# A change to a kernel

A Trainium2 kernel in raw Bass for eight cores. Each change is traced through the code before it is run; then its result is given, and at the end why.

## The inputs

From the reference program:

~~~python
kernel_name = 'mk_sandwich_d2_jaxref_1024_3e81e3'
~~~

The reference program's inputs, by name, type and shape, before any split over the cores:

~~~text
L0_attn_x: float32 [8, 4096, 1024]
L0_attn_gamma: float32 [1024]
L0_attn_w_qkv: float32 [3072, 1024]
L0_attn_w_out: float32 [1024, 1024]
L0_ffn_rhs: float32 [1024, 1024]
L1_attn_gamma: float32 [1024]
L1_attn_w_qkv: float32 [3072, 1024]
L1_attn_w_out: float32 [1024, 1024]
L1_ffn_qweights: int32 [6, 1024, 1024]
L1_ffn_scales: float32 [6, 1024, 64]
L1_ffn_biases: float32 [6, 1024]
L1_ffn_lora_a: float32 [6, 32, 1024]
L1_ffn_lora_b: float32 [6, 1024, 32]
L1_ffn_ln_gamma: float32 [3, 1024]
L1_ffn_ln_beta: float32 [3, 1024]
~~~

## The kernel

This version passes the check below. Parts that the changes do not touch are left out, as marked.

~~~python
import numpy as np
import ml_dtypes
import concourse.bass as bass
import concourse.mybir as mybir
from concourse.bass_utils import run_bass_kernel_spmd
F32 = mybir.dt.float32
BF16 = mybir.dt.bfloat16
I32 = mybir.dt.int32
AF = mybir.ActivationFunctionType
ALU = mybir.AluOpType
AX = mybir.AxisListType
BF = ml_dtypes.bfloat16
SEQ = 4096
D = 1024
NT = SEQ // 128
NQ = SEQ // 512
H = 8
DH = 128
NF = D // 128
SCALE_ATTN = float(DH) ** -0.5
C1 = float(np.sqrt(128.0))
MAGIC = 12582912.0
# ... lines 23 to 25 left out
class Prog:
# ... lines 27 to 33 left out
        self.xnT_free = [0, 0]
# ... lines 35 to 62 left out
    def c(self, name):
        return self.counts.get(name, 0)
    def add(self, eng, fn, waits=(), inc=None, dma=False, chain=True):
# ... lines 66 to 72 left out
        ws = [(s, v) for (s, v) in waits if s is not None and v > 0]
        for s, _ in ws:
            self.sem(s)
        self.steps.append((eng, fn, ws, out[:1], dma, chain))
        for extra in out[1:]:
            self.steps.append((eng, _nop, [], [extra], False, True))
        return self.counts[incs[0]] if incs else 0
    def barrier(self):
        ws = [(s, self.c(s)) for s in self.counts if self.c(s) > 0]
        for eng in self.ENGINES:
            self.add(eng, _nop, waits=ws)
    def emit(self):
        steps = self.steps
        with self.nc.Block() as block:
            for eng_name in self.ENGINES:
                def mk(name):
                    def f(eng):
                        hw = {}
                        own = {}
                        for (e, fn, waits, incs, dma, chain) in steps:
# ... lines 93 to 95 left out
                            if name != "tensor" and chain:
                                for (s, v) in own.items():
                                    if v > hw.get(s, 0):
                                        pend.append((s, v))
                                        hw[s] = v
                            for (s, v) in waits:
                                if v > hw.get(s, 0):
# ... lines 103 to 110 left out
                            for (s, a) in incs:
                                inst.then_inc(self.sems[s], a)
                                if not dma:
                                    own[s] = own.get(s, 0) + a
                    return f
                getattr(block, eng_name)(mk(eng_name))
class Mem:
# ... lines 118 to 137 left out
    def _at(self, name, shape, dtype, alias=None, sub=0):
        esize = {F32: 4, BF16: 2, I32: 4}[dtype]
# ... lines 140 to 148 left out
def emit_consts(p, M, io):
    nc = p.nc
    idb = nc.inline_tensor(np.eye(128, dtype=BF), "identb_c")
    p.add("sync", lambda e: e.dma_start(out=M.ident_bf[:], in_=idb.ap()),
          inc="dc", dma=True)
    p.add("vector", lambda e: e.memset(M.ones_col[:], 1.0), inc="vc")
    p.add("vector", lambda e: e.memset(M.onesK1[:], 1.0), inc="vc")
    p.add("vector", lambda e: e.memset(M.ones128[:], 1.0), inc="vc")
    p.add("vector", lambda e: e.memset(M.epscol[:], 1e-5), inc="vc")
    for key, dst in (("gcols", M.gcol), ("lgcols", M.lgcol), ("lbcols", M.lbcol),
                     ("bcols", M.bcol)):
        if key in io:
            p.add("sync", lambda e, ap=io[key], dst=dst: e.dma_start(out=dst[:], in_=ap),
# ... lines 162 to 164 left out
def engine_queues(p):
    def PE(fn, *waits, inc=False):
        p.add("tensor", fn, waits=[w for w in waits if w], inc="mm" if inc else None)
        return ("mm", p.c("mm"))
    def DV(fn, *waits):
        return ("ve", p.add("vector", fn, waits=[w for w in waits if w], inc="ve"))
    def AC(fn, *waits):
        return ("ae", p.add("scalar", fn, waits=[w for w in waits if w], inc="ae", chain=False))
    def GP(fn, *waits):
        return ("ge", p.add("gpsimd", fn, waits=[w for w in waits if w], inc="ge"))
    def DMA(out, in_, sem, *waits):
        v = p.add("sync", lambda e: e.dma_start(out=out, in_=in_),
                  waits=[w for w in waits if w], inc=sem, dma=True, chain=False)
        return (sem, v)
    return PE, DV, AC, GP, DMA
def rsqrt_eps(DV, var, y, vh, t, *waits):
    DV(lambda e: e.tensor_scalar(vh, var, 1e-5, -0.5, ALU.add, ALU.mult), *waits)
    DV(lambda e: e.tensor_scalar(y.bitcast(I32), vh.bitcast(I32), -0.5, 519526879.0,
                                 ALU.mult, ALU.add))
    for _ in range(3):
        DV(lambda e: e.scalar_tensor_tensor(t, y, y, vh, ALU.mult, ALU.mult))
        tok = DV(lambda e: e.tensor_scalar(y, t, 1.5, y, ALU.add, ALU.mult))
    return tok
def quantise_rhs(p, M, S, io, free):
    rhsT, rhs, rrow, rq = io["rhsT"], io["rhs"], io["rrow"], io["rq"]
    PE, DV, AC, GP, DMA = engine_queues(p)
    rb_free = None
    for o in range(NF):
        for hf in (0, 1):
            d = DMA(S.rb[:], rhsT[o * 128:(o + 1) * 128, hf * 512:(hf + 1) * 512], "rb", rb_free, *free)
            yield
            dst = S.rmx[:, o:o + 1] if hf == 0 else S.rin[:, o:o + 1]
            rb_free = DV(lambda e, dst=dst: e.tensor_reduce(dst, S.rb[:], AX.X, ALU.max,
                                                            apply_absolute_value=True), d)
    DV(lambda e: e.tensor_max(S.rmx[:], S.rmx[:], S.rin[:]))
    DV(lambda e: e.tensor_scalar(S.rsc[:], S.rmx[:], 1e-12, 1.0 / 127.0, ALU.max, ALU.mult))
    d = DV(lambda e: e.reciprocal(S.rin[:], S.rsc[:]))
    for k, c in ((0, S.rsc), (1, S.rin)):
        st = ("rr", p.add("sync", lambda e, k=k, c=c: e.dma_start(
            out=rrow[k].rearrange("(o p) -> p o", p=128), in_=c[:], allow_slow_non_contiguous=True),
            waits=[d], inc="rr", dma=True, chain=False))
    yield
    ri_in = DMA(S.ri[:], rrow[1:2, :].broadcast_to([128, D]), "ri", st, *free)
    q_free = rb_free
    for j in range(NF):
        for cols in (slice(0, 512), slice(512, 1024)):
            d = DMA(S.rb[:], rhs[j * 128:(j + 1) * 128, cols], "rb", rb_free)
            yield
            g = GP(lambda e, cols=cols: e.tensor_mul(S.rb[:], S.rb[:], S.ri[:, cols]),
                   d, ri_in)
            yield
            rb_free = DV(lambda e: e.tensor_scalar(S.rq[:], S.rb[:], MAGIC, -MAGIC, ALU.add,
                                                   ALU.add), g, q_free)
            q_free = DMA(rq[j][:, cols], S.rq[:], "rq", rb_free)
def fold_weights(p, M, S, io):
    qwT, scT, laN, lbT, wfold = (io[k] for k in ("qwT", "scT", "laN", "lbT", "wfold"))
    PE, DV, AC, GP, DMA = engine_queues(p)
# ... lines 222 to 225 left out
    def load_lora(i):
        lora_in[i] = [DMA(stg[k], src[i].rearrange("r (a b) -> r a b", b=256), f"fl{k}", stg_free)
                      for k, src in ((0, laN), (1, lbT))]
    q_free, s_free, o_free = [None] * 2, [None] * 2, [None] * 2
    q_in, mul = {}, {}
# ... lines 231 to 233 left out
    def load_q(n):
        i, j, s = n // NF, n % NF, n % 2
        q_in[n] = (DMA(S.fqi[:, s, :], qwT[i, j * 128:(j + 1) * 128, :], f"fq{s}", q_free[s]),
                   DMA(S.fsc[:, s, :], scT[i, 8 * j:8 * j + 8, :].unsqueeze(1).broadcast_to([8, 16, D]),
                       f"fs{s}", s_free[s]))
    def dequant(n):
        s = n % 2
        d1, d2 = q_in[n]
        qf = S.fqf[:, s, :]
        a = AC(lambda e: e.activation(qf, S.fqi[:, s, :], AF.Identity, bias=S.neg1[:],
                                      scale=1.0 / 7.5), d1, neg1_ok)
        s_free[s] = mul[n] = GP(lambda e: e.tensor_mul(qf, qf, S.fsc[:, s, :]), a, d2)
    def fold(n):
# ... lines 247 to 255 left out
        qf, out = S.fqf[:, s, :], S.fo[:, s, :]
        for hf in (0, 1):
# ... lines 258 to 261 left out
        if i % 2 == 0:
            lora_free = DV(lambda e: e.scalar_tensor_tensor(
                qf, LORA[:], 1.0, qf, ALU.mult, ALU.add, accum_out=S.fws[:, 0:1]), t, mul[n])
            DV(lambda e: e.tensor_scalar(S.fws[:, 1:2], S.fws[:, 0:1], 1.0 / D, None, ALU.mult))
            d = DV(lambda e: e.tensor_scalar(out, qf, S.fws[:, 1:2], None, ALU.subtract), o_free[s])
        else:
            d = lora_free = DV(lambda e: e.tensor_add(out, LORA[:], qf), t, mul[n], o_free[s])
        q_free[s] = d
        o_free[s] = DMA(wfold[i][:, j, :], out, f"fo{s}", d)
    lora_ok = None
    load_q(0)
    load_q(1)
    for _ in range(4):
        yield None
    for n in range(6 * NF):
# ... lines 277 to 279 left out
        if n + 2 < 6 * NF:
            load_q(n + 2)
        yield stg_free
def centre_biases(p, M, S, io, free):
    PE, DV, AC, GP, DMA = engine_queues(p)
    rb_free = None
    for i in range(3):
        for hf in (0, 1):
            d = DMA(S.rb[:], io["brow"][2 * i:2 * i + 1, hf * 512:(hf + 1) * 512].broadcast_to([128, 512]),
                    "rb", rb_free, *free)
            yield
            rb_free = DV(lambda e, hf=hf: e.reduce_sum(S.fws[:, hf:hf + 1], S.rb[:], axis=AX.X), d)
        DV(lambda e: e.tensor_add(S.fws[:, 0:1], S.fws[:, 0:1], S.fws[:, 1:2]))
        DV(lambda e: e.tensor_scalar(S.fws[:, 1:2], S.fws[:, 0:1], 1.0 / D, None, ALU.mult))
        DV(lambda e, i=i: e.tensor_scalar(M.bc[:, i, :], M.bcol[:, 2 * i, :], S.fws[:, 1:2], None,
                                          ALU.subtract), ("dc", p.dc))
class AttnMem:
    def __init__(self, nc, base):
        off = (base + 31) & ~31
        self.end = nc.sbuf_top
        self.at = {}
        def put(name, shape, dt, at=None):
            nonlocal off
            size = int(np.prod(shape[1:])) * {F32: 4, BF16: 2, I32: 4}[dt]
            o = off if at is None else at
            t = nc.alloc_sbuf_tensor_at("s_" + name, shape, dt, offset=o)
            if at is None:
                off += (size + 31) & ~31
            assert o + size <= self.end, (name, o + size, self.end)
            self.at[name] = o
            return t, o
        self.kT, okT = put("kT", [128, 8, 4096], BF16)
        self.v, ov = put("v", [128, 32, 1024], BF16)
        self.bst, _ = put("bst", [128, 2, 2, 6], F32)
        self.mv, _ = put("mv", [128, 2, 2], F32)
        self.r8, _ = put("r8", [128, 4], F32)
        self.y8, _ = put("y8", [128, 4], F32)
        self.t8, _ = put("t8", [128, 4], F32)
        self.cf, _ = put("cf", [128, 2, 2], F32)
        self.kmax, _ = put("kmax", [128, 8, 8], F32)
        self.qmax, _ = put("qmax", [128, 8, 8], F32)
        self.negM, _ = put("negM", [128, 8, 8], F32)
        self.gq, _ = put("gq", [128, 8], F32)
        self.sel, _ = put("sel", [128, 2, 128], BF16)
        self.rmx, _ = put("rmx", [128, 8], F32)
        self.rsc, _ = put("rsc", [128, 8], F32)
        self.rin, _ = put("rin", [128, 8], F32)
        self.eps, _ = put("eps", [128, 32], F32)
        self.fws, _ = put("fws", [128, 2], F32)
        self.neg1, _ = put("neg1", [128, 1], F32)
        self.wk, owk = put("wk", [128, 8, 1024], BF16)
        self.wq, owq = put("wq", [128, 8, 1024], BF16)
        self.wv, owv = put("wv", [128, 8, 1024], BF16)
        self.xnT, oxn = put("xnT", [128, 2, 8, 512], BF16)
        self.qst, oq = put("qst", [128, 8, 512], BF16)
        self.x, ox = put("x", [128, 3, 1024], F32)
        self.prep, opr = put("prep", [128, 2, 1024], BF16)
        self.sq, _ = put("sq", [128, 4, 512], BF16)
# ... lines 338 to 355 stand in the diff
        self.y, _ = put("y", [128, 2, 1024], F32, at=opr)
        self.rcp, _ = put("rcp", [128, 2, 512], F32, at=owv)
        self.hi, _ = put("hi", [128, 512], BF16, at=owv + 4096)
        self.lo, _ = put("lo", [128, 512], BF16, at=owv + 5120)
        self.qb, _ = put("qb", [128, 1024], BF16, at=owv + 6144)
        pc = owv + 11264
        self.pst, _ = put("pst", [128, 2, 6], F32, at=pc)
        self.pmv, _ = put("pmv", [128, 2, 2], F32, at=pc + 64)
        self.pc, _ = put("pc", [128, 2, 8], F32, at=pc + 96)
def emit_attn(p, M, S, io, layer, made=None, side=None, side_A=None, q1=None, ahead=None):
    x_src, x_dst = io["x_src"], io["x_dst"]
    wqkvT, woutT, qspill = io["wqkvT"], io["woutT"], io["qspill"]
    gc = M.gcol[:, layer, :]
    PE, DV, AC, GP, DMA = engine_queues(p)
# ... lines 370 to 372 left out
    gq_ok = DV(lambda e: e.tensor_scalar(S.gq[:], gc, SCALE_ATTN, None, ALU.mult), ("dc", p.dc))
    x_free = [None, None, None]
    x_in = {}
    def load_x(t):
        b = t % 3
        x_in[t] = DMA(S.x[:, b, :], x_src[t * 128:(t + 1) * 128, :], f"sx{b}", x_free[b])
    prep_free = [None, None]
    pb_free = [None, None]
    xnT_free = [None, None]
    applied = {}
    def prep_stats(t0):
        for i in (0, 1):
            xs = S.x[:, (t0 + i) % 3, :]
            for hf in (0, 1):
                DV(lambda e, xs=xs, i=i, hf=hf: e.bn_stats(
                    S.bst[:, i, hf, :], xs[:, hf * 512:(hf + 1) * 512]), x_in[t0 + i])
            d = DV(lambda e, i=i: e.bn_aggr(S.mv[:, i, :], S.bst[:, i, :, :]))
        r8, y8, cf = S.r8, S.y8, S.cf
        AC(lambda e: e.activation(r8[:, 0:2], S.mv[:, :, 1], AF.Sqrt), d)
        a = AC(lambda e: e.activation(r8[:, 2:4], S.mv[:, :, 1], AF.Sqrt, bias=M.epscol[:]), d,
# ... lines 393 to 395 left out
        DV(lambda e: e.tensor_scalar(r8[:, 0:2], r8[:, 0:2], 32.0, 1e-12, ALU.mult, ALU.max))
        DV(lambda e: e.reciprocal(r8[:, 0:2], r8[:, 0:2]))
        DV(lambda e: e.scalar_tensor_tensor(cf[:, :, 1], r8[:, 0:2], 32.0, y8[:, 0:2], ALU.mult,
                                            ALU.mult))
        for i in (0, 1):
            t, b = t0 + i, (t0 + i) % 3
            tok = DV(lambda e, i=i, b=b: e.tensor_scalar(
                S.prep[:, i, :], S.x[:, b, :], S.mv[:, i, 0:1], cf[:, i, 1:2],
                ALU.subtract, ALU.mult), prep_free[i])
            x_free[b] = tok
            applied[t] = tok
            if t + 3 < NT:
                load_x(t + 3)
    xn_ready = {}
    def transposes(t):
        C, i, s = t // 4, t % 2, (t // 4) % 2
# ... lines 412 to 415 left out
        prep_free[i] = tok
        ev = DV(lambda e, t=t, i=i, s=s: e.tensor_copy(
            S.xnT[:, s, :, (t % 4) * 128:(t % 4 + 1) * 128], M.pb[i][:]), tok, xnT_free[s])
        pb_free[i] = ev
        xn_ready[C] = ev
    w_in = {}
    def stage(m, fi):
        return S.wst[m * 8 + fi if m * 8 + fi < 20 else m * 8 + fi - 20]
    def load_w(m, off, tiles, *waits):
        for fi in tiles:
            w_in[m, fi] = DMA(stage(m, fi)[:], wqkvT[fi * 128:(fi + 1) * 128, off:off + D],
                              f"sw{m}{fi}", *waits)
    def cast_w(m, fi, eng):
        wb, g = ((S.wk, gc), (S.wq, S.gq), (S.wv, gc))[m]
        src = stage(m, fi)
        if eng == "v":
            tok = DV(lambda e: e.tensor_scalar(wb[:, fi, :], src[:], g[:, fi:fi + 1], None, ALU.mult),
                     w_in[m, fi], gq_ok)
        elif eng == "a":
            tok = AC(lambda e: e.activation(wb[:, fi, :], src[:], AF.Copy, scale=g[:, fi:fi + 1]),
                     w_in[m, fi], gq_ok)
        else:
            tok = GP(lambda e: e.tensor_scalar(wb[:, fi, :], src[:], g[:, fi:fi + 1], 0.0, ALU.mult,
                                               ALU.add), w_in[m, fi], gq_ok)
# ... lines 440 to 452 left out
        for fi in range(NF):
# ... lines 454 to 456 left out
    extra = side_A(p, M, S, io) if side_A else iter(())
    kt_free = None
    cast_all = []
    grp_free = [None] * 4
    nrm_free = [None, None]
    sq_free = [None] * 4
# ... lines 463 to 469 stand in the diff
        xn = made[C] if made else S.xnT[:, s]
        sq_tok = {}
        qe = None
        def norm(i):
            nonlocal nn
            b = nn % 2
            mv = PE(lambda e, i=i, b=b: e.matmul(pf[4 + b], M.ones128[:], S.sq[:, i % 4, :],
                                                 start=True, stop=True, skip_group_check=True),
                    sq_tok[i], nrm_free[b], ("vc", p.vc), inc=True)
            sq_free[i % 4] = mv
            dst = S.kmax if i < 8 else S.qmax
            nrm_free[b] = DV(lambda e, i=i, b=b, C=C: e.reduce_max(
                dst[:, i % 8, C:C + 1], pf[4 + b], axis=AX.X), mv)
            nn += 1
        for g in range(24):
# ... lines 485 to 488 left out
            for fi in range(NF):
# ... lines 490 to 493 left out
                else:
                    tt, hf = o // 2, o % 2
                    fn = lambda e, b=b, fi=fi, tt=tt, hf=hf, xn=xn: e.matmul(
                        pf[b], xn[:, fi, tt * 128:(tt + 1) * 128],
# ... lines 498 to 500 left out
            if g < 8:
                ev = AC(lambda e, o=o, b=b, C=C: e.activation(
                    S.kT[:, o, C * 512:(C + 1) * 512], pf[b], AF.Copy), tok, kt_free if C == NQ - 1 else None,
                    *(cast_all if C else ()))
                sq_tok[g] = GP(lambda e, o=o, C=C: e.tensor_mul(
                    S.sq[:, o % 4, :], S.kT[:, o, C * 512:(C + 1) * 512],
                    S.kT[:, o, C * 512:(C + 1) * 512]), ev, sq_free[g % 4])
                k_last = ev
            elif g < 16:
                ev = AC(lambda e, o=o, b=b: e.activation(S.qst[:, o, :], pf[b], AF.Copy),
                        tok, q_stored)
                sq_tok[g] = GP(lambda e, o=o: e.tensor_mul(
                    S.sq[:, o % 4, :], S.qst[:, o, :], S.qst[:, o, :]), ev, sq_free[g % 4])
                qe = ev
            else:
                ev = DV(lambda e, o=o, b=b, C=C: e.tensor_copy(
                    S.v[:, C * 4 + o // 2, (o % 2) * 512:(o % 2 + 1) * 512], pf[b]),
                    tok, *(cast_all if C else ()))
                v_last = ev
            grp_free[b] = ev
            if made is None and C == 0 and g < 16:
                cast_w(1 + g // 8, g % 8, "ag"[g % 2] if g < 8 else "vg"[g % 2])
                cast_all = [x for w in w_ok for x in w.items()]
            if g % 2 == 0 or g == 23:
                kt_free = next(extra, kt_free)
            if 3 <= g < 19:
                norm(g - 3)
# ... lines 528 to 533 stand in the diff
                    prep_stats(t)
                elif g == 8:
                    transposes(t)
                elif g == 9:
                    transposes(t + 1)
                elif g == 10:
                    prep_stats(t + 2)
# ... lines 541 to 543 left out
                    transposes(t + 3)
        xnT_free[s] = tok
    for _ in extra:
        pass
    if side_A:
        done = [(s, p.c(s)) for s in ("ve", "fo0", "fo1")]
        for eng in ("sync", "vector", "gpsimd"):
# ... lines 551 to 576 stand in the diff
    PO = [M.pb32[0][:], M.pb32[1][:]]
    st = {"rs": nrm_free[0], "misc": nrm_free[1], "hl": None}
    s_free = [(grp_free[0], grp_free[1]), (grp_free[2], grp_free[3])]
    po_free = [pb_free[0], pb_free[1]]
    rcp_free = [None, None]
    probs_free = [q_stored, q_stored, q_stored, q_stored]
    feat_free = [wo_ok, wo_ok]
# ... lines 584 to 592 left out
    def emit_S(i):
        qt, h, pr = steps[i]
        b = i % 2
        for n, (kc, q0, c0) in enumerate(pieces(qt, pr)):
            s_tok[i] = PE(lambda e, kc=kc, q0=q0, c0=c0, b=b, h=h, qt=qt: e.matmul(
                PS[b][:, c0:c0 + 512 - q0], S.kT[:, h, kc * 128:(kc + 1) * 128],
                S.q[:, qt % 2, h, q0:512], start=True, stop=True, skip_group_check=True),
                *((q_in[qt], k_last, *s_free[b]) if n == 0 else ()), inc=(n == 1))
        last_S[qt] = s_tok[i]
    def emit_exp(i):
        qt, h, pr = steps[i]
        b, w, sl = i % 2, width(qt, pr), i % 4
        tok = AC(lambda e, b=b, w=w, sl=sl, h=h, qt=qt: e.activation(
            S.probs[:, sl, 0:w], PS[b][:, 0:w], AF.Exp, bias=S.negM[:, h, qt:qt + 1], scale=1.0),
            s_tok[i], negM_ok, probs_free[sl])
        s_free[b] = (tok,)
        if pr >= 2 * qt:
            step = 512 if pr == 2 * qt else 256
            view = S.probs[:, sl, 0:2 * step].rearrange("p (a b) -> p a b", b=step)[:, :, 0:128]
            tok = GP(lambda e, view=view: e.affine_select(
                view, view, [[0, 2], [1, 128]], ALU.is_ge, 0.0, base=0, channel_multiplier=-1), tok)
        return tok
    def emit_AV(i, ready):
        qt, h, pr = steps[i]
        po, sl = PO[h % 2], i % 4
        n = 2 * qt + 2
        for k, (kc, q0, c0) in enumerate(pieces(qt, pr)):
            first, last = (pr == 0 and k == 0), (pr == n - 1 and k == 1)
            tok = PE(lambda e, kc=kc, q0=q0, c0=c0, sl=sl, h=h, po=po, first=first, last=last: e.matmul(
                po[:, q0:512], S.v[:, kc, h * 128:(h + 1) * 128], S.probs[:, sl, c0:c0 + 512 - q0],
                start=first, stop=last, skip_group_check=True),
                *((ready, v_last, po_free[h % 2]) if k == 0 else ()), inc=last)
        return tok
    def emit_RS(i, toks):
        qt, h, pr = steps[i]
        for k, (kc, q0, c0) in enumerate(pieces(qt, pr - 1) + pieces(qt, pr)):
            sl = (i - 1 + k // 2) % 4
            if qt == 0:
                out, ones = RS[:, q0:512], M.ones128[:]
                first = k == 0
            else:
                out, ones = RS[32 * k:32 * k + 32, q0:512], M.ones128[:, 0:32]
                first = pr == 1
            tok = PE(lambda e, out=out, ones=ones, sl=sl, c0=c0, q0=q0, first=first, pr=pr, qt=qt: e.matmul(
                out, ones, S.probs[:, sl, c0:c0 + 512 - q0], start=first,
                stop=(pr == 2 * qt + 1), skip_group_check=True),
                *((st["rs"], *toks) if k == 0 else ()), inc=(k == 3))
        probs_free[(i - 1) % 4] = probs_free[i % 4] = tok
        return tok
# ... lines 642 to 648 stand in the diff
            w = S.sel[:, 1 if qt == 0 else 0, :]
            PE(lambda e: e.matmul(MISC, w, hi, start=True, stop=False, skip_group_check=True),
               d, st["misc"], sel_ok)
            st["tot", k] = st["hl"] = PE(lambda e: e.matmul(
                MISC, w, lo, start=False, stop=True, skip_group_check=True), inc=True)
            st["misc"] = None
        def divide():
            l = st["misc"] = AC(lambda e: e.activation(S.rcp[:, k, :], MISC, AF.Ln), st["tot", k],
                                po_free[k], A_mm)
            r = AC(lambda e: e.activation(S.rcp[:, k, :], S.rcp[:, k, :], AF.Exp, scale=-1.0), l)
            f = DV(lambda e: e.tensor_mul(S.feat[:, qt % 2, h, :], PO[k], S.rcp[:, k, :]),
                   av, feat_free[qt % 2], r)
            po_free[k] = f
            st["feat", qt] = f
# ... lines 663 to 669 stand in the diff
        xb_in[t] = DMA(S.x[:, b, :], x_src[t * 128:(t + 1) * 128, :], f"sx{b}", xb_free[b], x_free_A[b])
    for t in range(3):
        load_xb(t)
    def out_group(qt, n):
        tt, hf = n // 2, n % 2
        t, ys = qt * 4 + tt, tt % 2
        for fi in range(NF):
            tok = PE(lambda e, fi=fi, tt=tt, hf=hf: e.matmul(
                MISC, S.feat[:, qt % 2, fi, tt * 128:(tt + 1) * 128],
                S.wo[:, fi, hf * 512:(hf + 1) * 512], start=(fi == 0), stop=(fi == NF - 1),
                skip_group_check=True),
                *((st["feat", qt], st["misc"], wo_ok) if fi == 0 else ()), inc=(fi == NF - 1))
        feat_free[qt % 2] = tok
        DV(lambda e: e.bn_stats(S.bst[:, tt % 2, hf, :], MISC), tok)
        st["misc"] = DV(lambda e: e.tensor_copy(S.y[:, ys, hf * 512:(hf + 1) * 512], MISC), y_free[ys])
        if hf == 1:
# ... lines 686 to 693 stand in the diff
        later.sort(key=lambda v: v[0])
    def run_later(upto):
        while later and later[0][0] <= upto:
            later.pop(0)[2]()
    def may_start(qt, n):
        return n % 2 == 0 or all(v[1] > qt * 4 + n // 2 - 3 for v in later)
    def aggregate(t):
        return DV(lambda e: e.bn_aggr(S.mv[:, t % 2, :], S.bst[:, t % 2, :, :]), st.get(("r", t % 2)))
    def rsqrt(out, tmp, var, tok):
        l = AC(lambda e: e.activation(tmp, var, AF.Ln, bias=M.epscol[:]), tok, ("vc", p.vc))
        return AC(lambda e: e.activation(out, tmp, AF.Exp, scale=-0.5), l)
    def scale_of(t, ag):
        i = t % 2
        st["r", i] = rsqrt(S.y8[:, i:i + 1], S.t8[:, i:i + 1], S.mv[:, i, 1:2], ag)
    def residual(t, src):
        i, b = t % 2, t % 3
        st["x", i] = r = DV(lambda e: e.scalar_tensor_tensor(
            S.x[:, b, :], src, S.y8[:, i:i + 1], S.x[:, b, :], ALU.mult, ALU.add), xb_in[t],
            st["r", i])
# ... lines 713 to 719 stand in the diff
        xs = S.x[:, b, :]
        def stats():
# ... lines 722 to 745 stand in the diff
            t, P = qt * 4 + tt, M.ps2[tt % 2]
            for hf in (0, 1):
                for fi in range(NF):
                    tok = PE(lambda e, fi=fi, tt=tt, hf=hf, P=P: e.matmul(
                        P[:, hf * 512:(hf + 1) * 512], S.feat[:, qt % 2, fi, tt * 128:(tt + 1) * 128],
                        S.wo[:, fi, hf * 512:(hf + 1) * 512], start=(fi == 0), stop=(fi == NF - 1),
                        skip_group_check=True),
                        *((st["feat", qt], *s_free[tt % 2], wo_ok) if fi == 0 else ()),
                        inc=(fi == NF - 1))
                DV(lambda e, hf=hf, P=P, tt=tt: e.bn_stats(S.bst[:, tt % 2, hf, :],
                                                           P[:, hf * 512:(hf + 1) * 512]), tok)
            scale_of(t, aggregate(t))
            if rest:
                for f in rest:
                    f()
# ... lines 761 to 768 stand in the diff
    N = len(steps)
    more = side(p, M, S, io, (A_mm, wo_ok)) if side else iter(())
    emit_S(0)
    emit_S(1)
    ready = {}
    todo = []
    out_q = []
    next_out = now = 0
    for i in range(N):
        qt, h, pr = steps[i]
# ... lines 779 to 782 left out
        if pr == 0 and h == 0:
            if qt > 0 and qt + 1 < NQ:
                q_free[(qt + 1) % 2] = last_S[qt - 1]
                load_q(qt + 1)
        av = emit_AV(i, ready[i])
        if pr % 2 == 1:
            rs = emit_RS(i, [ready[i - 1], ready[i]])
        while todo and todo[0][0] <= i:
            todo.pop(0)[1]()
        if pr == 2 * qt + 1:
            totals, divide = head_end(qt, h, av, rs)
# ... lines 794 to 797 left out
        if ahead and qt == NQ - 1 and h == 6 and pr == 0:
            for _ in more:
                pass
            ahead.send(last_S[qt - 1])
        run_later(i)
        if out_q and i >= next_out and st["misc"] and may_start(*out_q[0]):
            per = max(1, (2 * qt + 2) * H // 9)
            assert out_q[0][0] == qt - 1
            out_group(*out_q.pop(0))
            next_out = (next_out if next_out > i - per else i) + per
    for _, f in todo:
        f()
    assert not out_q
    run_later(now + 18)
# ... lines 812 to 818 stand in the diff
        def put(name, shape, dt, at):
            return nc.alloc_sbuf_tensor_at("m_" + name, shape, dt, offset=at)
        k = S.at["kT"]
        self.x = put("x", [128, 10, 1024], F32, k)
        self.y = put("y", [128, 2, 1024], F32, k + 49152)
        self.rs = put("rs", [128, 1024], F32, k + 57344)
# ... lines 825 to 831 left out
            return t
        self.bs2, self.mv2 = col("bs2", [128, 2, 6]), col("mv2", [128, 2, 2])
        self.sum, self.ssq = col("sum", [128, 2, 2]), col("ssq", [128, 2])
        self.m1, self.v1, self.s1 = [col(n, [128, 2]) for n in ("m1", "v1", "s1")]
        self.r1, self.nb1 = col("r1", [128, 2]), col("nb1", [128, 2])
        self.sv, self.sve, self.l2 = [col(n, [128, 2]) for n in ("sv", "sve", "l2")]
# ... lines 838 to 844 stand in the diff
    x_src, x_dst, wqkvT = io["x_src"], io["x_dst"], io["wqkvT"]
    PE, DV, AC, GP, DMA = engine_queues(p)
    ident = M.ident_bf[:]
    TRQ = M.pb
    TRX = [b.bitcast(BF16).rearrange("p (a b) -> p a b", b=128) for b in M.pf[4:6]]
    NB = NT // 2
    x_in, q_tok, qT_tok, y_tok, x2_tok, xn_tok, rdy = {}, {}, {}, {}, {}, {}, {}
    def X(t):
        return Z.x[:, t % 10, :]
    def load_x(t):
        x_in[t] = DMA(X(t), x_src[t * 128:(t + 1) * 128, :], f"mx{t % 10}", F["x"][t % 10],
                      F["xs"][t % 10], hand["x"][t])
    def load_q(t):
        q_tok[t] = DMA(Z.q[:, t % 4, :], io["q1"][t], f"mq{t % 4}", F["q"][t % 4],
                        hand["q"][t])
    free = yield
    w_ok = [DMA(Z.w[:, 0:4, :], io["rq"][0:4].rearrange("j p o -> p j o"), "mw0", free,
                ("rq", p.c("rq")))]
    hand = yield
    F = {"x": [hand["S"]] * 10, "xs": [None] * 10, "q": [hand["AV"]] * 4}
    for t in range(4):
        load_q(t)
    w_ok.append(DMA(Z.w[:, 4:8, :], io["rq"][4:8].rearrange("j p o -> p j o"), "mw1", hand["S"]))
    rs_ok = DMA(Z.rs[:], io["rrow"][0:1, :].broadcast_to([128, D]), "mr", hand["S"], ("rr", p.c("rr")))
    for t in range(10):
        load_x(t)
    after = yield
    F.update({"y": [None] * 2, "qT": [None] * 2, "trq": list(after["po"]),
              "trx": [after["rs"], after["misc"]], "ps": list(after["ps"]), "prep": [None] * 2,
              "st": list(after["xb"])})
    gc = M.gcol[:, 1, :]
    gq_ok = DV(lambda e: e.tensor_scalar(S.gq[:], gc, SCALE_ATTN, None, ALU.mult), ("dc", p.dc))
    wlist = [(m, fi) for m in range(3) for fi in range(NF)]
    w_in = {}
    def load_w(n):
# ... lines 880 to 892 stand in the diff
        i = t % 2
        for j in range(NF):
            tok = PE(lambda e, j=j: e.transpose(TRQ[i][:, j, :], Z.q[:, t % 4, j * 128:(j + 1) * 128],
                                                ident),
                     *((q_tok[t], F["trq"][i], ("dc", p.dc)) if j == 0 else ()), inc=(j == NF - 1))
        F["q"][t % 4] = tok
        if t + 4 < NT:
            load_q(t + 4)
# ... lines 901 to 903 left out
    def G(t):
        i = t % 2
        for hf in (0, 1):
            for j in range(NF):
                tok = PE(lambda e, j=j, hf=hf: e.matmul(
                    M.ps2[i][:, hf * 512:(hf + 1) * 512], Z.qT[:, i, j, :],
                    Z.w[:, j, hf * 512:(hf + 1) * 512], start=(j == 0), stop=(j == NF - 1)),
                    *((qT_tok[t], *w_ok, F["ps"][i]) if j == 0 else ()), inc=(j == NF - 1))
        F["qT"][i] = g_tok[t] = tok
    def Y(t):
        i = t % 2
        y = F["ps"][i] = DV(lambda e: e.scalar_tensor_tensor(
            Z.y[:, i, :], M.ps2[i][:], 1.0, Z.rs[:], ALU.mult, ALU.mult,
            accum_out=Z.sum[:, 0, i:i + 1]), g_tok[t], rs_ok, F["y"][i])
        y_tok[t] = rdy["jk"] = AC(lambda e: e.activation(
            Z.junk[:], Z.y[:, i, :], AF.Square, accum_out=Z.ssq[:, i:i + 1]), y, rdy.get("e1"),
            rdy.get("jk"))
    def E1(n):
        DV(lambda e: e.tensor_scalar(Z.m1[:], Z.sum[:, 0, :], 1.0 / D, None, ALU.mult))
        DV(lambda e: e.tensor_mul(Z.v1[:], Z.m1[:], Z.m1[:]))
        DV(lambda e: e.scalar_tensor_tensor(Z.v1[:], Z.ssq[:], 1.0 / D, Z.v1[:], ALU.mult,
                                            ALU.subtract), y_tok[2 * n + 1])
        d = rdy["e1"] = DV(lambda e: e.tensor_add(Z.v1[:], Z.v1[:], S.eps[:, 2 * n:2 * n + 2]))
        rdy["s1"] = AC(lambda e: e.activation(Z.s1[:], Z.v1[:], AF.Sqrt), d)
    def E2(n):
        DV(lambda e: e.reciprocal(Z.r1[:], Z.s1[:]), rdy["s1"], rdy.get("z"))
        d = DV(lambda e: e.scalar_tensor_tensor(Z.nb1[:], Z.m1[:], -1.0, Z.r1[:], ALU.mult, ALU.mult))
        for i in (0, 1):
            t = 2 * n + i
            a = rdy["z"] = AC(lambda e, i=i: e.activation(
                Z.y[:, i, :], Z.y[:, i, :], AF.Identity, bias=Z.nb1[:, i:i + 1],
                scale=Z.r1[:, i:i + 1]), d)
            x2_tok[t] = F["y"][i] = GP(lambda e, t=t, i=i: e.tensor_add(X(t), X(t), Z.y[:, i, :]),
                                       a, x_in[t])
            F["xs"][t % 10] = DMA(x_dst[t * 128:(t + 1) * 128, :], X(t), f"mo{t % 10}", x2_tok[t])
    def L1(n):
        for i in (0, 1):
            t = 2 * n + i
            for hf in (0, 1):
                DV(lambda e, t=t, hf=hf: e.bn_stats(Z.bs2[:, hf, :], X(t)[:, hf * 512:hf * 512 + 512]),
                   x2_tok[t])
            d = DV(lambda e, i=i: e.bn_aggr(Z.mv2[:, i, :], Z.bs2[:]), rdy.get("sv"))
        AC(lambda e: e.activation(Z.sv[:], Z.mv2[:, :, 1], AF.Sqrt), d, rdy.get("l1"))
        rdy["sv"] = AC(lambda e: e.activation(Z.sve[:], Z.mv2[:, :, 1], AF.Sqrt, bias=M.epscol[:]))
    def L2(n):
        DV(lambda e: e.reciprocal(Z.sve[:], Z.sve[:]), rdy["sv"])
        DV(lambda e: e.tensor_mul(Z.l2[:], Z.sv[:], Z.sve[:]))
        rdy["l1"] = DV(lambda e: e.tensor_scalar(Z.l2[:], Z.l2[:], 32.0, 1e-12, ALU.mult, ALU.max))
        DV(lambda e: e.reciprocal(Z.l2[:], Z.l2[:]))
        DV(lambda e: e.scalar_tensor_tensor(Z.cf[:], Z.l2[:], 32.0, Z.sve[:], ALU.mult, ALU.mult),
           rdy.get("xn"))
        d = rdy["l1"] = DV(lambda e: e.scalar_tensor_tensor(Z.nb[:], Z.mv2[:, :, 0], -1.0, Z.cf[:],
                                                            ALU.mult, ALU.mult))
        for i in (0, 1):
            t = 2 * n + i
            xn_tok[t] = F["x"][t % 10] = rdy["xn"] = AC(lambda e, t=t, i=i: e.activation(
                S.prep[:, i, :], X(t), AF.Identity, bias=Z.nb[:, i:i + 1], scale=Z.cf[:, i:i + 1]),
                d, F["prep"][i])
            if t + 10 < NT:
                load_x(t + 10)
    def T(t):
# ... lines 965 to 970 left out
        F["trx"][i] = AC(lambda e: e.activation(
            Z.xn[t // 4][:, :, t % 4 * 128:(t % 4 + 1) * 128], TRX[i], AF.Copy), tok,
            g_tok[NT - 1] if t // 4 == NQ - 1 else None)
# ... lines 974 to 997 left out
        for _ in range(2):
# ... lines 999 to 1002 left out
class FfnMem:
    def __init__(self, nc, base):
        off = (base + 31) & ~31
        end = nc.sbuf_top
        def put(name, shape, dt, at=None):
            nonlocal off
            size = int(np.prod(shape[1:])) * {F32: 4, BF16: 2, I32: 4}[dt]
            o = off if at is None else at
            t = nc.alloc_sbuf_tensor_at("f_" + name, shape, dt, offset=o)
            if at is None:
                off += (size + 31) & ~31
            assert o + size <= end, (name, o + size, end)
            return t, o
# ... lines 1016 to 1018 left out
        self.xp, _ = put("xp", [128, 2, 1024], F32)
        self.prep, _ = put("prep", [128, 4, 1024], BF16)
        self.r, _ = put("r", [128, 2, 512], F32)
        self.u, _ = put("u", [128, 2, 512], BF16)
        self.sq, _ = put("sq", [128, 5, 512], BF16)
        self.yf, oyf = put("yf", [128, 2, 1024], F32)
        self.xf, _ = put("xf", [128, 2, 1024], F32)
        self.b5f, _ = put("b5f", [64, 1024], F32, at=oyf)
        self.b5, _ = put("b5", [64, 1024], BF16)
        self.s32, _ = put("s32", [64, 128], BF16)
        self.bst, _ = put("bst", [128, 2, 6], F32)
        self.bsp, _ = put("bsp", [128, 2, 6], F32)
        self.mv, _ = put("mv", [128, 2], F32)
        self.mp, _ = put("mp", [128, 2], F32)
        self.cf, _ = put("cf", [128, 2, 4], F32)
        self.rr, _ = put("rr", [128, 2, 4], F32)
def emit_f1(p, M, F, io):
    wfold, brow, x_src, x_dst = io["wfold"], io["brow"], io["x_src"], io["x_dst"]
    PE, DV, AC, GP, DMA = engine_queues(p)
# ... lines 1038 to 1040 left out
    S = {"h_free": [None] * 6, "prep_free": [None] * 4, "xp_free": [None] * 2, "tr_free": None,
# ... lines 1042 to 1048 left out
    def load_xp(t):
        b = t % 2
        xp_in[t] = DMA(F.xp[:, b, :], x_src[t * 128:(t + 1) * 128, :], f"fx{b}", S["xp_free"][b])
    def pro_stats(t):
        b, k = t % 2, t % 4
        xs, cf = F.xp[:, b, :], F.cf[:, b, :]
        for hf in (0, 1):
            DV(lambda e, hf=hf: e.bn_stats(F.bsp[:, hf, :], xs[:, hf * 512:(hf + 1) * 512]),
               xp_in[t])
        DV(lambda e: e.bn_aggr(F.mp[:], F.bsp[:]))
        rsqrt_eps(DV, F.mp[:, 1:2], cf[:, 0:1], cf[:, 2:3], cf[:, 3:4], prepped.get(t - 2))
        d = DV(lambda e: e.scalar_tensor_tensor(cf[:, 1:2], F.mp[:, 0:1], -1.0, cf[:, 0:1],
                                                ALU.mult, ALU.mult))
        prepped[t] = S["xp_free"][b] = AC(lambda e: e.activation(
            F.prep[:, k, :], xs, AF.Identity, bias=cf[:, 1:2], scale=cf[:, 0:1]), d,
            S["prep_free"][k])
        if t + 2 < NT:
            load_xp(t + 2)
    def pro_transpose(t):
# ... lines 1068 to 1073 left out
        S["prep_free"][k] = tok
        hb = h_buf[g]
        h_ready[g] = S["tr_free"] = AC(lambda e: e.activation(
            F.h[hb][:, :, t % 4 * 128:(t % 4 + 1) * 128], TR, AF.Copy), tok,
# ... lines 1078 to 1082 left out
    def stat(oc, sq):
        k, s = sq
        t = PE(lambda e: e.matmul(ST, M.ones128[:], F.sq[:, k, :], start=(oc == 0),
# ... lines 1086 to 1089 left out
    def Y1(g, blk, hook):
        i, hb, yb = 2 * blk, h_buf[g], g % 4
        sqt = []
        for oc in range(NF):
# ... lines 1094 to 1100 left out
            ev = S["m_free"][b] = AC(lambda e, oc=oc, b=b: e.activation(
                F.yg[yb][:, oc, :], pf[b], AF.Identity, bias=M.bc[:, blk, oc:oc + 1]),
# ... lines 1103 to 1105 left out
            sqt.append((k, GP(lambda e, oc=oc, k=k: e.tensor_mul(
                F.sq[:, k, :], F.yg[yb][:, oc, :], F.yg[yb][:, oc, :]), ev, S["sq_free"][k])))
# ... lines 1108 to 1112 left out
        rs = F.r[:, k, :]
        def norm():
            for o in range(NF - 3, NF):
                t = stat(o, sqt[o])
            S["st_free"] = a = AC(lambda e: e.activation(
                rs, ST, AF.Sqrt, bias=M.epscol[:], scale=1.0 / D), t, S["r_free"][k], ("vc", p.vc))
            DV(lambda e: e.reciprocal(rs, rs), a)
        def act(ocs):
            for oc in ocs:
                n = S["nu"] % 2
                S["nu"] += 1
                d = DV(lambda e, oc=oc, n=n: e.tensor_mul(F.u[:, n, :], F.yg[yb][:, oc, :], rs),
                       S["u_free"][n])
                g_ready[g] = S["u_free"][n] = AC(lambda e, oc=oc, n=n: e.activation(
                    F.yg[yb][:, oc, :], F.u[:, n, :], AF.Gelu, bias=M.lbcol[:, blk, oc:oc + 1],
                    scale=M.lgcol[:, blk, oc:oc + 1]), d, ("dc", p.dc))
# ... lines 1129 to 1131 left out
    def Y2(g, blk, hook):
        i, hb, yb = 2 * blk + 1, h_buf[g], g % 4
        for oc in range(NF):
# ... lines 1135 to 1141 left out
            S["m_free"][b] = DV(lambda e, oc=oc, b=b: e.scalar_tensor_tensor(
                F.h[hb][:, oc, :], pf[b], M.bcol[:, i, oc:oc + 1], F.h[hb][:, oc, :],
                ALU.add, ALU.add), tok, h_used[g], ("dc", p.dc))
# ... lines 1145 to 1147 left out
    def load_xf(t):
        b = t % 2
        xf_in[t] = DMA(F.xf[:, b, :], x_src[t * 128:(t + 1) * 128, :], f"fr{b}", S["xf_free"][b])
    def Y2_last(g, hook):
        hb, yb = h_buf[g], g % 4
        def tile(tt):
            t, k = g * 4 + tt, tt % 2
            cols = slice(tt * 128, (tt + 1) * 128)
            bs = []
            for hf in (0, 1):
# ... lines 1158 to 1171 left out
                DV(lambda e, b=b, hf=hf: e.bn_stats(F.bst[:, hf, :], pf[b]), tok)
# ... lines 1173 to 1179 left out
            for hf, b in enumerate(bs):
                a = S["m_free"][b] = AC(lambda e, b=b, hf=hf: e.activation(
                    F.yf[:, k, hf * 512:(hf + 1) * 512], pf[b], AF.Identity, bias=rr[:, 1:2],
                    scale=rr[:, 0:1]), d, S["yf_free"][k], b5_ok)
            xb = t % 2
# ... lines 1185 to 1191 left out
        for tt in range(4):
# ... lines 1193 to 1212 left out
        at(s, lambda t=t: pro_transpose(t))
# ... lines 1214 to 1216 left out
        at(s, lambda i=i: load_w(i))
# ... lines 1218 to 1243 left out
def _new_prog():
# ... lines 1245 to 1247 left out
    M = Mem(nc)
    return nc, p, M
def _finish(p):
    p.add("sync", _nop, waits=[(s, p.c(s)) for s in ("do0", "do1")])
    p.emit()
def build_fused_program():
    nc, p, M = _new_prog()
    S = AttnMem(nc, M.off)
# ... lines 1256 to 1275 left out
    rq = nc.dram_tensor("rq", [8, 128, D], BF16, kind="Internal").ap()
    rhs = nc.dram_tensor("rhs", [D, D], F32, kind="ExternalInput").ap()
    qspill = nc.dram_tensor("qspill", [NQ, 128, H, 512], BF16, kind="Internal").ap()
# ... lines 1279 to 1282 left out
    Z = MidMem(nc, S)
    mid = emit_mid(p, M, S, Z, dict(base, x_src=xbuf, x_dst=xbuf, wqkvT=wqkvT1))
    next(mid)
    mid.send(emit_attn(p, M, S, io, 0, side=quantise_rhs, q1=q1, ahead=mid))
# ... lines 1287 to 1289 left out
    emit_attn(p, M, S, io, 1, Z.xn, side_A=fold_weights, side=centre_biases)
# ... lines 1291 to 1316 left out
def kernel(**inputs):
    ins = {k: np.asarray(v) for k, v in inputs.items()}
    w = _layout_weights(ins)
    xs = [np.ascontiguousarray(ins["L0_attn_x"][b]) for b in range(8)]
# ... lines 1321 to 1325 left out
~~~

## The check

Each version is built for the chip and then run in the instruction-level simulator with its race detector on. The run must end, and the outputs must be finite and agree with the reference within bounds. A version can fail by a data race, a semaphore race, a deadlock, NaN or inf, wrong values, a read of memory that it has not written, or a refusal by the build. The simulator fills memory that was never written with NaN and refuses most reads of bytes that still belong to an earlier tile.

## Change 1, to the kernel above

~~~diff
--- before.py
+++ after.py
@@ -338,18 +338,20 @@
         self.wst = [put(f"wst{i}", [128, 1024], F32,
                         at=ov + 61440 - 4096 * i if i < 12 else okT + (i - 12) * 8192 + 4096)[0]
                     for i in range(20)]
-        self.fqi, _ = put("fqi", [128, 2, 1024], I32, at=oxn + 8192)
-        self.fqf, _ = put("fqf", [128, 2, 1024], F32, at=oxn + 8192)
+        self.fqi, _ = put("fqi", [128, 2, 1024], I32, at=oxn)
+        self.fqf, _ = put("fqf", [128, 2, 1024], F32, at=oxn)
         self.fsc, _ = put("fsc", [128, 2, 1024], F32, at=ox)
         self.fla, _ = put("fla", [32, 1024], BF16, at=ox + 8192)
         self.flb, _ = put("flb", [32, 1024], BF16, at=ox + 10240)
         self.fo, _ = put("fo", [128, 2, 1024], BF16, at=opr)
         self.wo = self.wq
-        self.wost = [put(f"wost{i}", [128, 1024], F32, at=(owk if i < 4 else owv) + i % 4 * 4096)[0]
+        self.wost = [put(f"wost{i}", [128, 1024], F32,
+                         at=owk + i * 4096 if i < 4 else ox + (i - 4) * 4096 if i < 7 else opr)[0]
                      for i in range(8)]
         self.q, _ = put("q", [128, 2, 8, 512], BF16, at=oxn)
         self.feat, _ = put("feat", [128, 2, 8, 512], BF16, at=owk)
         self.probs, _ = put("probs", [128, 4, 1024], BF16, at=oq)
+        self.dl, _ = put("dl", [128, 2, 1024], F32, at=oq)
         self.rb, _ = put("rb", [128, 512], F32, at=owv + 8192)
         self.ri, _ = put("ri", [128, 1024], F32, at=owv + 12288)
         self.rq, _ = put("rq", [128, 512], BF16, at=owv + 10240)
@@ -463,7 +465,26 @@
     q_stored = None
     q_store = {}
     ng = nn = 0
-    kv_last = None
+    wo_in = {}
+    q_in, q_free = {}, [None, None]
+    def load_q(qt):
+        q_in[qt] = DMA(S.q[:, qt % 2, :, :], qspill[qt], f"sq{qt % 2}", q_free[qt % 2], q_store[qt])
+    def load_wo(tiles, *waits):
+        for fi in tiles:
+            wo_in[fi] = DMA(S.wost[fi][:], woutT[fi * 128:(fi + 1) * 128, :], f"sw0{fi}", *waits)
+    def centre_wo(fi, wq_free):
+        for hf in (0, 1):
+            DV(lambda e, hf=hf: e.bn_stats(
+                S.bst[:, 0, hf, :], S.wost[fi][:, hf * 512:(hf + 1) * 512]), wo_in[fi])
+        DV(lambda e: e.bn_aggr(S.mv[:, 0, :], S.bst[:, 0, :, :]))
+        return DV(lambda e: e.tensor_scalar(
+            S.wo[:, fi, :], S.wost[fi][:], S.mv[:, 0, 0:1], None, ALU.subtract), wq_free)
+    def guards():
+        for C in range(1, NQ):
+            DV(lambda e, C=C: e.tensor_max(S.kmax[:, :, C], S.kmax[:, :, C], S.kmax[:, :, C - 1]))
+        DV(lambda e: e.tensor_scalar(S.negM[:], S.qmax[:], -0.5 * C1, None, ALU.mult))
+        return DV(lambda e: e.scalar_tensor_tensor(S.negM[:], S.kmax[:], -0.5 / C1, S.negM[:],
+                                                   ALU.mult, ALU.add))
     for C in range(NQ):
         s = C % 2
         xr = xn_ready.get(C)
@@ -528,6 +549,22 @@
             if g == 17:
                 q_stored = DMA(qspill[C], S.qst[:], "sqs", qe, sq_tok[15])
                 q_store[C] = q_stored
+            if C == NQ - 1:
+                if g == 7:
+                    load_wo(range(4), tok)
+                if g == 15:
+                    wq_free = tok
+                if g == (16 if side_A else 8):
+                    for _ in extra:
+                        pass
+                    ends = [(n, p.c(n)) for n in ("ve", "ae", "ge", "fo0", "fo1") if p.c(n)]
+                    q_free[0] = xnT_free[0]
+                    load_wo(range(4, 8), *ends, *prep_free)
+                    load_q(0)
+                if g >= 16:
+                    wo_ok = centre_wo(g - 16, wq_free)
+                if g == 20:
+                    negM_ok = guards()
             if made is None and C + 1 < NQ:
                 t = 4 * C + 4
                 if g == 2:
@@ -551,26 +588,8 @@
             p.add(eng, _nop, waits=done)
     A_mm = ("mm", p.c("mm"))
     sq_done = sq_tok[15]
-    for C in range(1, NQ):
-        DV(lambda e, C=C: e.tensor_max(S.kmax[:, :, C], S.kmax[:, :, C], S.kmax[:, :, C - 1]))
-    DV(lambda e: e.tensor_scalar(S.negM[:], S.qmax[:], -0.5 * C1, None, ALU.mult))
-    negM_ok = DV(lambda e: e.scalar_tensor_tensor(S.negM[:], S.kmax[:], -0.5 / C1, S.negM[:],
-                                                  ALU.mult, ALU.add))
-    q_in = {}
-    q_free = [A_mm, A_mm]
-    def load_q(qt):
-        q_in[qt] = DMA(S.q[:, qt % 2, :, :], qspill[qt], f"sq{qt % 2}", q_free[qt % 2], q_store[qt])
-    load_q(0)
+    q_free[1] = A_mm
     load_q(1)
-    wo_in = [DMA(S.wost[fi][:], woutT[fi * 128:(fi + 1) * 128, :], f"sw0{fi}", A_mm)
-             for fi in range(NF)]
-    for fi in range(NF):
-        for hf in (0, 1):
-            DV(lambda e, fi=fi, hf=hf: e.bn_stats(
-                S.bst[:, 0, hf, :], S.wost[fi][:, hf * 512:(hf + 1) * 512]), wo_in[fi])
-        DV(lambda e: e.bn_aggr(S.mv[:, 0, :], S.bst[:, 0, :, :]))
-        wo_ok = DV(lambda e, fi=fi: e.tensor_scalar(
-            S.wo[:, fi, :], S.wost[fi][:], S.mv[:, 0, 0:1], None, ALU.subtract), A_mm)
     steps = [(qt, h, pr) for qt in range(NQ) for h in range(H) for pr in range(2 * qt + 2)]
     RS, MISC = pf[4], pf[5]
     PS = [M.ps2[0], M.ps2[1]]
@@ -642,7 +661,7 @@
     def head_end(qt, h, av, rs):
         k = h % 2
         hi, lo = S.hi[:], S.lo[:]
-        DV(lambda e: e.tensor_copy(hi, RS), rs, st["hl"], wo_ok)
+        DV(lambda e: e.tensor_copy(hi, RS), rs, st["hl"])
         d = DV(lambda e: e.tensor_sub(lo, RS, hi))
         st["rs"] = d
         def totals():
@@ -663,7 +682,7 @@
             if h == H - 1 and qt + 1 < NQ:
                 out_q.extend((qt, n) for n in range(8))
         return totals, divide
-    xb_in, xb_free = {}, [A_mm, A_mm, A_mm]
+    xb_in, xb_free = {}, [wo_ok] * 3
     x_free_A = list(x_free)
     def load_xb(t):
         b = t % 3
@@ -686,8 +705,8 @@
             ag = aggregate(t)
             queue(t, (4, lambda: scale_of(t, ag)), (6, lambda: residual(t, S.y[:, ys, :])))
             if q1 is not None:
-                stats, centre, scale, integers = quantise(t)
-                queue(t, (8, stats), (10, centre), (13, scale), (18, integers))
+                stats, root, centre, scale, integers = quantise(t, S.x[:, t % 3, :], x_done)
+                queue(t, (8, stats), (10, centre), (12, root), (14, scale), (18, integers))
     x_done, q_done, later = {}, {}, []
     def queue(t, *parts):
         later.extend((now + d, t, f) for d, f in parts)
@@ -713,7 +732,7 @@
         xb_free[b] = x_done[t] = DMA(x_dst[t * 128:(t + 1) * 128, :], S.x[:, b, :], f"so{b}", r)
         if q1 is None and t + 3 < NT:
             load_xb(t + 3)
-    def quantise(t):
+    def quantise(t, d, d_free):
         i, b = t % 2, t % 3
         c = [S.pc[:, i, n:n + 1] for n in range(8)]
         mean, var = S.pmv[:, i, 0:1], S.pmv[:, i, 1:2]
@@ -722,24 +741,30 @@
             for hf in (0, 1):
                 DV(lambda e, hf=hf: e.bn_stats(S.pst[:, hf, :], xs[:, hf * 512:(hf + 1) * 512]))
             st["a", i] = DV(lambda e: e.bn_aggr(S.pmv[:, i, :], S.pst[:]), st.get(("s", i)))
+        def root():
+            st["s", i] = rsqrt(c[1], c[2], var, st["a", i])
         def centre():
-            DV(lambda e: e.tensor_scalar(xs, xs, mean, None, ALU.subtract), x_done[t])
-            DV(lambda e: e.tensor_reduce(c[0], xs, AX.X, ALU.max, apply_absolute_value=True))
-            st["s", i] = rsqrt(c[1], c[2], var, st["a", i])
+            DV(lambda e: e.tensor_scalar(d, xs, mean, None, ALU.subtract), d_free.get(t))
+            DV(lambda e: e.tensor_reduce(c[0], d, AX.X, ALU.max, apply_absolute_value=True))
         def scale():
             DV(lambda e: e.tensor_scalar(c[3], c[0], c[1], 1e-12, ALU.mult, ALU.max), st["s", i])
             DV(lambda e: e.reciprocal(c[4], c[3]))
             DV(lambda e: e.scalar_tensor_tensor(c[5], c[4], 127.0, c[1], ALU.mult, ALU.mult))
             DV(lambda e: e.scalar_tensor_tensor(S.eps[:, t:t + 1], c[4], 127.0 * 127.0 * 1e-5, c[4],
                                                 ALU.mult, ALU.mult))
-            st["t", i] = DV(lambda e: e.tensor_scalar(xs, xs, c[5], MAGIC, ALU.mult, ALU.add))
+            st["t", i] = DV(lambda e: e.tensor_scalar(d, d, c[5], MAGIC, ALU.mult, ALU.add))
         def integers():
-            a = xb_free[b] = AC(lambda e: e.activation(S.qb[:], xs, AF.Copy, bias=-MAGIC),
-                                st["t", i], q_done.get(t - 1), wo_ok)
+            if 12 <= t < NT - 4:
+                a = DV(lambda e: e.tensor_scalar(S.qb[:], d, -MAGIC, None, ALU.add), q_done.get(t - 1))
+            else:
+                a = AC(lambda e: e.activation(S.qb[:], d, AF.Copy, bias=-MAGIC), st["t", i],
+                       q_done.get(t - 1), wo_ok)
+            st["n", i] = xb_free[b] = a
+            x_free_A[b] = x_done[t]
             q_done[t] = DMA(q1[t], S.qb[:], "qb", a)
             if t + 3 < NT:
                 load_xb(t + 3)
-        return stats, centre, scale, integers
+        return stats, root, centre, scale, integers
     def last_tiles():
         qt, rest = NQ - 1, None
         for tt in range(4):
@@ -761,8 +786,9 @@
             residual(t, P[:])
             s_free[tt % 2] = (st["x", t % 2],)
             if q1 is not None:
-                stats, *rest = quantise(t)
+                stats, root, *rest = quantise(t, S.dl[:, tt % 2, :], {t: st.get(("n", t % 2))})
                 stats()
+                root()
         if rest:
             for f in rest:
                 f()
@@ -812,7 +838,7 @@
     if ahead:
         ahead.send({"S": last_S[NQ - 1], "AV": av, "x": x_done, "q": q_done})
     last_tiles()
-    return {"xb": xb_free, "ps": [s_free[0][0], s_free[1][0]], "po": po_free, "rs": st["rs"],
+    return {"xb": [(xb_free[b], x_free_A[b]) for b in range(3)], "ps": [s_free[0][0], s_free[1][0]], "po": po_free, "rs": st["rs"],
             "misc": st["misc"], "all": [(n, p.c(n)) for n in ("mm", "ve", "ae", "qb", "rq") if p.c(n)]}
 class MidMem:
     def __init__(self, nc, S):
@@ -838,7 +864,7 @@
         self.cf, self.nb = col("cf", [128, 2]), col("nb", [128, 2])
         self.q = put("q", [128, 4, 1024], BF16, S.at["v"])
         self.xn = [put(f"xn{C}", [128, 8, 512], BF16,
-                       S.at["v"] + (C + 1) * 8192 if C < 7 else S.at["xnT"]) for C in range(NQ)]
+                       S.at["v"] + (C + 1) * 8192 if C < 7 else S.at["xnT"] + 8192) for C in range(NQ)]
         self.w = put("w", [128, 8, 1024], BF16, S.at["xnT"])
         self.qT = put("qT", [128, 2, 8, 128], BF16, S.at["sq"])
 def emit_mid(p, M, S, Z, io):
@@ -880,13 +906,13 @@
         m, fi = wlist[n]
         off = (D, 0, 2 * D)[m]
         w_in[n] = DMA(S.x[:, n % 3, :], wqkvT[fi * 128:(fi + 1) * 128, off:off + D], f"sx{n % 3}",
-                      F["st"][n % 3])
+                      *F["st"][n % 3])
     def cast_w(n):
         m, fi = wlist[n]
         wb, g = ((S.wk, gc), (S.wq, S.gq[:]), (S.wv, gc))[m]
-        F["st"][n % 3] = GP(lambda e: e.tensor_scalar(
+        F["st"][n % 3] = (GP(lambda e: e.tensor_scalar(
             wb[:, fi, :], S.x[:, n % 3, :], g[:, fi:fi + 1], 0.0, ALU.mult, ALU.add),
-            w_in[n], gq_ok, *(after["all"] if n == 0 else ()))
+            w_in[n], gq_ok, *(after["all"] if n == 0 else ())),)
         if n + 3 < 24:
             load_w(n + 3)
     def Q(t):
~~~

### Trace

1. Hunks in order.
 - AttnMem: `fqi`/`fqf` move from `oxn + 8192` to `oxn`; `wost` 4 to 6 move from `owv` to `ox`, and 7 moves to `opr`; new `dl` [128,2,1024] F32 lies at `oq`.
 - Phase A head: `load_q` moves here; `load_wo`, `centre_wo` and `guards` become functions.
 - Group loop, C = 7: these are issued at g = 7, 8 or 16, 15, 16 to 23, and 20.
 - After the loop: the old block goes; `q_free[1] = A_mm` and `load_q(1)` stay.
 - `head_end`: the `wo_ok` wait on `hi` goes. `xb_free` starts as `[wo_ok] * 3`.
 - `quantise`: takes `d` and `d_free`; `root` is split off; `integers` may run on vector; `x_free_A` is updated.
 - `last_tiles`: uses `dl`. The return has pairs in "xb", which mid unpacks. `xn[7]` moves to `xnT + 8192`.

2. Byte sums. `xnT` is 2·8·512·2 = 16384, with halves at oxn and oxn+8192. `fqf` is 2·1024·4 = 8192, the lower half exactly. `xn7` is 8·512·2 = 8192, the upper half exactly. `wost[0..3]` fill `wk` (16384). `wost[4..6]` fill `x` (12288). `wost[7]` is 4096, exactly `prep`, and stops before `sq`. `dl` is 8192, the same as `probs` and `qst`. No new extent leaves its host buffer.

3. Is `wk` idle at `load_wo(range(4), tok)`, C = 7, g = 7? Groups 0 to 7 make kT; the lines picking the weight are left out, but the evacuation `S.kT[:, o, ...]` for `g < 8` shows the role. `tok` is the last matmul of group 7. The Trainium skill's tensor page says matmuls finish in program order, so all reads of `wk` precede it. `norm` keeps its own `mv`, so `tok` is not rebound. Closed.

4. Layer 0, g = 8: `load_wo(range(4, 8), *ends, *prep_free)`. The last `prep_stats` is in C = 6, because it needs `C + 1 < NQ`; every x read is then a vector instruction counted in "ve". `prep` is read by PE transposes, whose tokens are `prep_free`. Both are waited. Semaphores `sw04` to `sw07` had their first fill waited by `cast_w`, whose work is within the counts. Nothing open.

5. Layer 1, g = 16. Are the fold's buffers at rest? Generator yields are 4 + 2·48 = 100. Pulls per C are 12 even groups plus g = 23, so 13; the last yield is reached at C = 7, g = 16 (7·13 + 9 = 100), and `for _ in extra` there drains any rest anyway. `fsc` is read on gpsimd ("ge"), `fqi` on scalar ("ae"), `fla`/`flb` by PE under tokens `t` that vector waits for, and `fo` by DMAs on `fo0`/`fo1`. All are in `ends`. `prep_free` is None there and gets filtered. The staging lines of the fold are left out, but they are unchanged. Ordered.

6. `load_q(0)` writes S.q slot 0 = oxn to +8192. In layer 0 that is xnT slot 0, last read by C = 6: `xnT_free[s] = tok` gives that token, and C = 7 reads slot 1. In layer 1 C = 7 reads `xn7` in the upper half, untouched. The fold's use of the lower half is covered because the same sync queue waited for `ends` just before. `q_store[0]` covers the DRAM side. `load_q(1)` waits `A_mm`. Closed by `q_free[1] = A_mm`.

7. Could the new sync waits deadlock? Every token waited is already counted earlier in the step list, and each engine emits in that order. The `qspill[7]` store at g = 17 queues behind `load_wo`, whose waits are on older steps only. No cycle forms.

8. `centre_wo(g - 16, wq_free)`: `wq_free` is group 15's token, the last q group. wost 0 is loaded at g = 7. `fi` is a parameter, so the lambdas bind properly. Its `bn_stats` and `bn_aggr` reuse `bst`/`mv`; vector waits for its own increments through `chain`, and phase A has no later `prep_stats`. The last `wo_ok` is fi = 7 at g = 23 and covers all eight. `feat_free = [wo_ok, wo_ok]` guards the `wk` bytes.

9. `guards()` at g = 20: norms run for `3 <= g < 19`, so norm(15) is emitted at g = 18. kmax and qmax column 7 are complete in vector order. The values match the old ones.

10. Removed `wo_ok` on `hi` at owv+4096: wost no longer lies there. The remaining occupant is `wv`, read by PE in phase A; `rs` is a later matmul token. `rcp` keeps `A_mm`. Fine.

11. `xb_free = [wo_ok] * 3` protects wost 4 to 6 in `x`. wost 7 under `S.y` slot 0 was read by vector, and `S.y` is written by vector with `chain`.

12. `quantise`, ordinary tile: centre at +10 in place waits `x_done[t]`; root at +12, scale at +14. Does stats(t) meet an unset ("s", i) or a `c[1]` still needed by t−2? At the smallest `per` of 3 (4·8 // 9), tiles t−2 and t are four groups apart, at least 9 steps even when catching up. scale(t−2) at 14 comes before stats(t) at 17. `root` waits ("a", i), a vector token after scale(t−2). Held.

13. `integers` for t = 12 to 27: vector `tensor_scalar(S.qb[:], d, -MAGIC, None, ALU.add)`, fp32 in SBUF to bf16 in SBUF, which is legal. d holds MAGIC plus an integer up to 127, so the subtraction is exact and bf16 holds it. The qb reuse waits `q_done.get(t - 1)`; `chain` orders it after scale. Same values as the scalar form.

14. `last_tiles`: `dl` overlays `probs`. What orders centre(28) after the last AV and RS reads? Vector's `bn_stats` of out tile 28 waits a matmul issued after them, and PE completes in order. Slot reuse: t = 30 takes ("n", 0), set by integers(28) when rest ran at tt = 1; t = 31 takes ("n", 1), set by integers(29) at tt = 2. Tile 28 merely gets tile 26's token. x slot 1 reload for t = 31 waits a(28) and `x_done[28]` through `x_free_A`. That closes the missing in-place wait.

15. Mid: `*F["st"][n % 3]` unpacks (a, x_done) pairs; `cast_w` stores a one-tuple with its trailing comma. Slots end with tiles 30, 31, 29, all set. Z.w spans both xnT halves; `xn7` still waits `g_tok[NT - 1]`. The fold's first `fqi` write meets Z.w bytes read by the same G as before, only the lower four j; lines 1287 to 1289 and the mid tail are left out, so the order is not visible, though G(t) reads both halves alike.

16. Weighing. No fault was found. The riskiest new access is the early load of wost 4 to 7 over x and prep, closed by `load_wo(range(4, 8), *ends, *prep_free)`; next is `dl` over `probs`, closed by the matmul waits in `last_tiles`. The remaining doubt is in omitted lines: the placement of Z's columns and junk, and the join before layer 1. The forecast is a pass.

Verdict before the run: it passes the check (chance of passing: 86 in 100).

### Result

The version passed the check. It also gave the right result on a Trainium2 chip.

## Why change 1 passed

A near version failed with a data race:

~~~text
RaceCondition: Single-core race (core 0)
WRITE(m_qT_156) without proper synchronization with prior op READ(s_y_120) which is Activation instruction #1016, but this WRITE is only synchronized with Activation instructions through #1015.
Prior Instruction I-7513 : ACT Activation wait:S[qb]>=496 out=[dt.bfloat16@s_qb_124_set:[[1024, 128], [1, 1024]]] in=[dt.float32@s_y_120_set+1024:[[2048, 128], [1, 1024]], -12582912, 1, 0] func=ActivationFunctionType.Copy  update:S[ae]++1
Current Instruction I-2984 : DVE TensorCopy wait:S[mm]>=1409 out=[dt.bfloat16@m_qT_156_set:[[2048, 128], [1, 1024]]] in=[dt.bfloat16@pp3_set:[[2048, 128], [1, 1024]]]  update:S[ve]++1
~~~

From that version to this one:

~~~diff
--- before.py
+++ after.py
@@ -352,4 +352,5 @@
         self.feat, _ = put("feat", [128, 2, 8, 512], BF16, at=owk)
         self.probs, _ = put("probs", [128, 4, 1024], BF16, at=oq)
+        self.dl, _ = put("dl", [128, 2, 1024], F32, at=oq)
         self.rb, _ = put("rb", [128, 512], F32, at=owv + 8192)
         self.ri, _ = put("ri", [128, 1024], F32, at=owv + 12288)
@@ -786,5 +787,5 @@
             s_free[tt % 2] = (st["x", t % 2],)
             if q1 is not None:
-                stats, root, *rest = quantise(t, S.y[:, tt % 2, :], {t: st.get(("n", t % 2))})
+                stats, root, *rest = quantise(t, S.dl[:, tt % 2, :], {t: st.get(("n", t % 2))})
                 stats()
                 root()
~~~

The easiest place to break is the scratch for the last four quantised tiles. `y` lies at `opr` and takes 8192 bytes, so it covers `prep` and then `sq`; its slot 1 is exactly `sq`. The middle phase puts `qT` at `S.at["sq"]` and starts with `"qT": [None] * 2`, so the first evacuation into `qT` carries no wait for scalar reads.

The near version passed `S.y[:, tt % 2, :]` as `d`. Its I-7513 waits `S[qb]>=496`, which is 31 stores of 16, so it is `integers` of tile 31, and it reads slot 1 (`s_y_120_set+1024`). I-2984 on vector waits only `S[mm]>=1409` and writes `m_qT_156` over those bytes. Vector was ordered after scalar only through #1015, and the read is #1016.

`dl` at `oq` moves that late scalar read away. No printed middle-phase buffer lies at `oq`, though the `col` and `junk` placements are left out. `last_tiles` takes its residual from `P[:]`, as it did before the change; the remaining slot 1 reads by `residual` are vector's own and precede the `qT` write under `chain`. The start of `dl` over `probs` is covered because `centre` follows a `bn_stats` that waits on an output matmul issued after the last probability reads, and the Trainium skill's tensor page has matmuls complete in program order. The overlap rule comes from the code and the message.

The trace in hindsight. The forecast was right. Step 14 did the deciding work: it covers the start of `dl` over `probs` and the reuse of its slots, and both hold on recount (tile 30 gets tile 28's token, tile 31 gets tile 29's). The gap is at the other end of the life of `d`: step 15 checks `Z.w` and `xn7` but never sets `qT` at `S.at["sq"]` against `S.y` slot 1 or asks what the middle phase writes at `oq`, which is the hazard the near version hit. Step 15 also left the join before layer 1 open on left-out lines; the simulator's pass settles that for the checker, and the chip run gave the right result.

To carry over. When late work on one engine gets a scratch buffer that aliases others, check both ends: what ordered the old occupant's readers before it, and whether the next phase's first writer of those bytes waits for the new last reader's engine.
